# QKV and rotary stage: the tail of the six-pair pipeline shared out anew between GpSimd, the Vector engine and the Scalar engine

A Trainium2 kernel in raw Bass, reviewed for correctness before it was run.

## The reference

~~~python
import numpy as np
import jax
import jax.numpy as jnp
def _softmax(x, axis=-1):
    return jax.nn.softmax(x, axis=axis)
def _gelu(x):
    return jax.nn.gelu(x, approximate=True)
def _silu(x):
    return jax.nn.silu(x)
def _sigmoid(x):
    return jax.nn.sigmoid(x)
def _layernorm(x, axis=-1, eps=1e-05):
    m = jnp.mean(x, axis=axis, keepdims=True)
    v = jnp.var(x, axis=axis, keepdims=True)
    return (x - m) / jnp.sqrt(v + eps)
def _scatter_add(tgt, idx, src, axis=0):
    return tgt.at[idx].add(src)
def _segment_sum(src, seg, n):
    return jax.ops.segment_sum(src, seg, n)
kernel_name = 'mk_prb_d2_jaxref_r8_9050da'
def setup_inputs(seed: int=0):
    np.random.seed(seed)
    _w = jnp.asarray
    def _L0_attn_setup():
        import jax, jax.numpy as jnp
        import numpy as np
        N_HEADS = 32
        N_KV_HEADS = 8
        DIM = 512
        HEAD_DIM = DIM // N_HEADS
        N_REP = N_HEADS // N_KV_HEADS
        ROPE_THETA = 10000.0
        def _apply_rope(x):
            seq = x.shape[2]
            hd = x.shape[-1]
            inv_freq = 1.0 / ROPE_THETA ** (jnp.arange(0, hd, 2, dtype=jnp.float32) / hd)
            angles = jnp.arange(seq, dtype=jnp.float32)[:, None] * inv_freq[None, :]
            cos = jnp.cos(angles)[None, None]
            sin = jnp.sin(angles)[None, None]
            x1 = x[..., 0::2]
            x2 = x[..., 1::2]
            r1 = x1 * cos - x2 * sin
            r2 = x1 * sin + x2 * cos
            return jnp.stack([r1, r2], axis=-1).reshape(x.shape)
        key = jax.random.key(seed)
        k1, k2, k3 = jax.random.split(key, 3)
        bs, seq = (1, 256)
        x = jax.random.normal(k1, (bs, seq, DIM), dtype=jnp.float32)
        w_qkv = jax.random.normal(k2, (DIM, HEAD_DIM * (N_HEADS + 2 * N_KV_HEADS)), dtype=jnp.float32) * 0.02
        w_o = jax.random.normal(k3, (N_HEADS * HEAD_DIM, DIM), dtype=jnp.float32) * 0.02
        return {'x': x, 'w_qkv': w_qkv, 'w_o': w_o}
    _L0_attn_in = _L0_attn_setup()
    def _L0_ffn_setup():
        import jax, jax.numpy as jnp
        import numpy as np
        B, S, H, I, R = (4, 32, 512, 1792, 4)
        def _anemll_linear(x, w, su, sv):
            w_eff = w * (su @ sv)
            return jnp.einsum('bsh,oh->bso', x, w_eff)
        key = jax.random.key(seed)
        ks = jax.random.split(key, 10)
        sd = 0.02
        return {'x': jax.random.normal(ks[0], (B, S, H), dtype=jnp.float32), 'gate_w': jax.random.normal(ks[1], (I, H), dtype=jnp.float32) * sd, 'gate_su': jax.random.normal(ks[2], (I, R), dtype=jnp.float32) * 0.5, 'gate_sv': jax.random.normal(ks[3], (R, H), dtype=jnp.float32) * 0.5, 'up_w': jax.random.normal(ks[4], (I, H), dtype=jnp.float32) * sd, 'up_su': jax.random.normal(ks[5], (I, R), dtype=jnp.float32) * 0.5, 'up_sv': jax.random.normal(ks[6], (R, H), dtype=jnp.float32) * 0.5, 'down_w': jax.random.normal(ks[7], (H, I), dtype=jnp.float32) * sd, 'down_su': jax.random.normal(ks[8], (H, R), dtype=jnp.float32) * 0.5, 'down_sv': jax.random.normal(ks[9], (R, I), dtype=jnp.float32) * 0.5}
    _L0_ffn_in = _L0_ffn_setup()
    def _L1_attn_setup():
        import jax, jax.numpy as jnp
        import numpy as np
        HDC_DIM = 512
        N_HEADS = 4
        HEAD_DIM = HDC_DIM // N_HEADS
        def _ste_sign(w):
            alpha = jnp.mean(jnp.abs(w), axis=-1, keepdims=True)
            hard = alpha * jnp.sign(w)
            hard = jnp.where(hard == 0, alpha, hard)
            return jax.lax.stop_gradient(hard - w) + w
        key = jax.random.key(seed)
        kx, kq, kk, kv = jax.random.split(key, 4)
        B, T = (4, 256)
        x = jax.random.normal(kx, (B, T, HDC_DIM), dtype=jnp.float32)
        bv_q = jax.random.normal(kq, (N_HEADS, HEAD_DIM), dtype=jnp.float32) * 0.02
        bv_k = jax.random.normal(kk, (N_HEADS, HEAD_DIM), dtype=jnp.float32) * 0.02
        bv_v = jax.random.normal(kv, (N_HEADS, HEAD_DIM), dtype=jnp.float32) * 0.02
        return {'x': x, 'bv_q': bv_q, 'bv_k': bv_k, 'bv_v': bv_v}
    _L1_attn_in = _L1_attn_setup()
    def _L1_ffn_setup():
        import jax, jax.numpy as jnp
        import numpy as np
        DIM = 512
        HID = 1376
        R = 16
        SCALING = 32.0 / 16.0
        def _lora_linear(x, w, a, b):
            base = jnp.einsum('bsd,od->bso', x, w)
            low = jnp.einsum('bsr,or->bso', jnp.einsum('bsd,rd->bsr', x, a), b)
            return base + low * SCALING
        key = jax.random.key(seed)
        ks = jax.random.split(key, 10)
        s_in = 1.0 / np.sqrt(DIM)
        s_hid = 1.0 / np.sqrt(HID)
        return {'x': jax.random.normal(ks[0], (4, 256, DIM), jnp.float32), 'w1': jax.random.normal(ks[1], (HID, DIM), jnp.float32) * s_in, 'w3': jax.random.normal(ks[2], (HID, DIM), jnp.float32) * s_in, 'w2': jax.random.normal(ks[3], (DIM, HID), jnp.float32) * s_hid, 'lora_A1': jax.random.normal(ks[4], (R, DIM), jnp.float32) * s_in, 'lora_B1': jax.random.normal(ks[5], (HID, R), jnp.float32) * 0.02, 'lora_A3': jax.random.normal(ks[6], (R, DIM), jnp.float32) * s_in, 'lora_B3': jax.random.normal(ks[7], (HID, R), jnp.float32) * 0.02, 'lora_A2': jax.random.normal(ks[8], (R, HID), jnp.float32) * s_hid, 'lora_B2': jax.random.normal(ks[9], (DIM, R), jnp.float32) * 0.02}
    _L1_ffn_in = _L1_ffn_setup()
    _d = {'L0_attn_x': _L0_attn_in['x'], 'L0_attn_w_qkv': _L0_attn_in['w_qkv'], 'L0_attn_w_o': _L0_attn_in['w_o'], 'L0_ffn_gate_w': _L0_ffn_in['gate_w'], 'L0_ffn_gate_su': _L0_ffn_in['gate_su'], 'L0_ffn_gate_sv': _L0_ffn_in['gate_sv'], 'L0_ffn_up_w': _L0_ffn_in['up_w'], 'L0_ffn_up_su': _L0_ffn_in['up_su'], 'L0_ffn_up_sv': _L0_ffn_in['up_sv'], 'L0_ffn_down_w': _L0_ffn_in['down_w'], 'L0_ffn_down_su': _L0_ffn_in['down_su'], 'L0_ffn_down_sv': _L0_ffn_in['down_sv'], 'L1_attn_bv_q': _L1_attn_in['bv_q'], 'L1_attn_bv_k': _L1_attn_in['bv_k'], 'L1_attn_bv_v': _L1_attn_in['bv_v'], 'L1_ffn_w1': _L1_ffn_in['w1'], 'L1_ffn_w3': _L1_ffn_in['w3'], 'L1_ffn_w2': _L1_ffn_in['w2'], 'L1_ffn_lora_A1': _L1_ffn_in['lora_A1'], 'L1_ffn_lora_B1': _L1_ffn_in['lora_B1'], 'L1_ffn_lora_A3': _L1_ffn_in['lora_A3'], 'L1_ffn_lora_B3': _L1_ffn_in['lora_B3'], 'L1_ffn_lora_A2': _L1_ffn_in['lora_A2'], 'L1_ffn_lora_B2': _L1_ffn_in['lora_B2']}
    _x0 = _d['L0_attn_x']
    _d['L0_attn_x'] = jax.random.normal(jax.random.fold_in(jax.random.key(seed), 1), (2, 512, 512), dtype=_x0.dtype)
    del _x0
    return _d
def reference(L0_attn_x, L0_attn_w_qkv, L0_attn_w_o, L0_ffn_gate_w, L0_ffn_gate_su, L0_ffn_gate_sv, L0_ffn_up_w, L0_ffn_up_su, L0_ffn_up_sv, L0_ffn_down_w, L0_ffn_down_su, L0_ffn_down_sv, L1_attn_bv_q, L1_attn_bv_k, L1_attn_bv_v, L1_ffn_w1, L1_ffn_w3, L1_ffn_w2, L1_ffn_lora_A1, L1_ffn_lora_B1, L1_ffn_lora_A3, L1_ffn_lora_B3, L1_ffn_lora_A2, L1_ffn_lora_B2):
    def _L0_attn_ref(x, w_qkv, w_o):
        import jax, jax.numpy as jnp
        import numpy as np
        N_HEADS = 32
        N_KV_HEADS = 8
        DIM = 512
        HEAD_DIM = DIM // N_HEADS
        N_REP = N_HEADS // N_KV_HEADS
        ROPE_THETA = 10000.0
        def _apply_rope(x):
            seq = x.shape[2]
            hd = x.shape[-1]
            inv_freq = 1.0 / ROPE_THETA ** (jnp.arange(0, hd, 2, dtype=jnp.float32) / hd)
            angles = jnp.arange(seq, dtype=jnp.float32)[:, None] * inv_freq[None, :]
            cos = jnp.cos(angles)[None, None]
            sin = jnp.sin(angles)[None, None]
            x1 = x[..., 0::2]
            x2 = x[..., 1::2]
            r1 = x1 * cos - x2 * sin
            r2 = x1 * sin + x2 * cos
            return jnp.stack([r1, r2], axis=-1).reshape(x.shape)
        bs, seq, _ = x.shape
        qkv = x @ w_qkv
        q_sz = N_HEADS * HEAD_DIM
        kv_sz = N_KV_HEADS * HEAD_DIM
        xq = qkv[..., :q_sz].reshape(bs, seq, N_HEADS, HEAD_DIM).transpose(0, 2, 1, 3)
        xk = qkv[..., q_sz:q_sz + kv_sz].reshape(bs, seq, N_KV_HEADS, HEAD_DIM).transpose(0, 2, 1, 3)
        xv = qkv[..., q_sz + kv_sz:].reshape(bs, seq, N_KV_HEADS, HEAD_DIM).transpose(0, 2, 1, 3)
        xq = _apply_rope(xq)
        xk = _apply_rope(xk)
        keys = jnp.repeat(xk, N_REP, axis=1)
        values = jnp.repeat(xv, N_REP, axis=1)
        scale = 1.0 / jnp.sqrt(jnp.float32(HEAD_DIM))
        scores = jnp.einsum('bhsd,bhtd->bhst', xq, keys) * scale
        causal = jnp.tril(jnp.ones((seq, seq), dtype=bool))[None, None]
        scores = jnp.where(causal, scores, -jnp.inf)
        probs = jax.nn.softmax(scores, axis=-1)
        out = jnp.einsum('bhst,bhtd->bhsd', probs, values)
        out = out.transpose(0, 2, 1, 3).reshape(bs, seq, N_HEADS * HEAD_DIM)
        return out @ w_o
    def _L0_ffn_ref(x, gate_w, gate_su, gate_sv, up_w, up_su, up_sv, down_w, down_su, down_sv):
        import jax, jax.numpy as jnp
        import numpy as np
        B, S, H, I, R = (4, 32, 512, 1792, 4)
        def _anemll_linear(x, w, su, sv):
            w_eff = w * (su @ sv)
            return jnp.einsum('bsh,oh->bso', x, w_eff)
        a = _anemll_linear(x, gate_w, gate_su, gate_sv)
        b = _anemll_linear(x, up_w, up_su, up_sv)
        d = jax.nn.silu(a) * b
        return _anemll_linear(d, down_w, down_su, down_sv)
    def _L1_attn_ref(x, bv_q, bv_k, bv_v):
        import jax, jax.numpy as jnp
        import numpy as np
        HDC_DIM = 512
        N_HEADS = 4
        HEAD_DIM = HDC_DIM // N_HEADS
        def _ste_sign(w):
            alpha = jnp.mean(jnp.abs(w), axis=-1, keepdims=True)
            hard = alpha * jnp.sign(w)
            hard = jnp.where(hard == 0, alpha, hard)
            return jax.lax.stop_gradient(hard - w) + w
        B, T, D = x.shape
        H, HD = (N_HEADS, HEAD_DIM)
        scale = HD ** (-0.5)
        q_bind = _ste_sign(bv_q)
        k_bind = _ste_sign(bv_k)
        v_bind = _ste_sign(bv_v)
        xh = x.reshape(B, T, H, HD)
        Q = xh * q_bind
        K = xh * k_bind
        V = xh * v_bind
        scores = jnp.einsum('bthd,bshd->bhts', Q, K) * scale
        causal = jnp.tril(jnp.ones((T, T), dtype=bool))
        attn = jnp.where(causal, jax.nn.sigmoid(scores * 4.0), 0.0)
        out = jnp.einsum('bhts,bshd->bthd', attn, V)
        return out.reshape(B, T, D)
    def _L1_ffn_ref(x, w1, w3, w2, lora_A1, lora_B1, lora_A3, lora_B3, lora_A2, lora_B2):
        import jax, jax.numpy as jnp
        import numpy as np
        DIM = 512
        HID = 1376
        R = 16
        SCALING = 32.0 / 16.0
        def _lora_linear(x, w, a, b):
            base = jnp.einsum('bsd,od->bso', x, w)
            low = jnp.einsum('bsr,or->bso', jnp.einsum('bsd,rd->bsr', x, a), b)
            return base + low * SCALING
        h1 = _lora_linear(x, w1, lora_A1, lora_B1)
        h3 = _lora_linear(x, w3, lora_A3, lora_B3)
        g = jax.nn.silu(h1) * h3
        return _lora_linear(g, w2, lora_A2, lora_B2)
    x = L0_attn_x
    xn = _layernorm(x, axis=-1)
    x = x + _L0_attn_ref(xn, L0_attn_w_qkv, L0_attn_w_o) + _L0_ffn_ref(xn, L0_ffn_gate_w, L0_ffn_gate_su, L0_ffn_gate_sv, L0_ffn_up_w, L0_ffn_up_su, L0_ffn_up_sv, L0_ffn_down_w, L0_ffn_down_su, L0_ffn_down_sv)
    xn = _layernorm(x, axis=-1)
    x = x + _L1_attn_ref(xn, L1_attn_bv_q, L1_attn_bv_k, L1_attn_bv_v) + _L1_ffn_ref(xn, L1_ffn_w1, L1_ffn_w3, L1_ffn_w2, L1_ffn_lora_A1, L1_ffn_lora_B1, L1_ffn_lora_A3, L1_ffn_lora_B3, L1_ffn_lora_A2, L1_ffn_lora_B2)
    return x
_drawn_inputs = setup_inputs
def setup_inputs(seed=0):
    import zlib
    import numpy as np
    out = dict(_drawn_inputs(seed))
    spreads = {}
    factors = {}
    for name, (base, spread) in spreads.items():
        noise = np.random.default_rng([zlib.crc32(name.encode()), seed]).standard_normal(out[name].shape)
        drawn = base * np.exp(spread * noise) if base else spread * noise
        out[name] = jnp.asarray(drawn.astype(out[name].dtype))
    for name, factor in factors.items():
        out[name] = (out[name] * factor).astype(out[name].dtype)
    return out
~~~

## The kernel before

This version passed the check below.

Parts that the change does not touch are left out, as marked.

~~~python
import concourse.bass as bass
from concourse import mybir
from contextlib import ExitStack
import numpy as np
F32 = mybir.dt.float32
F32R = mybir.dt.float32r
ALU = mybir.AluOpType
ACT = mybir.ActivationFunctionType
AXX = mybir.AxisListType.X
P = 128
B, S, D = 2, 512, 512
T = B * S
NT = T // P
NJ = S // P
NC = D // P
HEADS, KV, HD = 32, 8, 16
REP = HEADS // KV
FR = HD // 2
GROUPS = B * KV
STK = 3 * HD + 1
H1 = 4
EPS = 1e-5
NEG = -1.0e30
QW = (HEADS + 2 * KV) * HD
CH0, CH1 = 1792 // P, 11
STEPS = 16 * CH0
# ... lines 27 to 37 left out
class Norm:
    def __init__(self, nc, ctx, tag, src, dst, need, bank, ident, xT_hi, xT_lo, side="left"):
        sb = lambda n, s, d=F32: ctx.enter_context(nc.sbuf_tensor(f"{tag}_{n}", s, d, side=side))
        sem = lambda n: nc.alloc_semaphore(f"{tag}_{n}")
        self.src, self.dst, self.need, self.bank = src, dst, need, bank
        self.stats = sb("stats", [P, NT, 6])
        self.mv = sb("mv", [P, NT, 2])
        self.std = sb("std", [P, NT])
        self.rstd = sb("rstd", [P, NT])
        self.ident, self.xT_hi, self.xT_lo = ident, xT_hi, xT_lo
# ... lines 48 to 55 left out
    def dve_stats(self, dve, t):
        dve.wait_ge(*self.need(t))
        dve.bn_stats(self.stats[:, t, :], self.src[:, t, :]).then_inc(self.raw, 1)
        dve.wait_ge(self.raw, t + 1)
        dve.bn_aggr(self.mv[:, t, :], self.stats[:, t, :]).then_inc(self.stat, 1)
    def act_std(self, act, t):
        act.wait_ge(self.stat, t + 1)
        act.activation(self.std[:, t:t + 1], self.mv[:, t, 1:2], ACT.Sqrt, bias=EPS, scale=1.0).then_inc(self.stdd, 1)
    def dve_norm(self, dve, t):
        dve.wait_ge(self.stdd, t + 1)
        dve.reciprocal(self.rstd[:, t:t + 1], self.std[:, t:t + 1]).then_inc(self.rst, 1)
        dve.wait_ge(self.rst, t + 1)
        dve.tensor_scalar(self.dst[:, t, :], self.src[:, t, :], self.mv[:, t, 0:1], self.rstd[:, t:t + 1],
                          ALU.subtract, ALU.mult).then_inc(self.normed, 1)
    def pe_transpose(self, pe, t, bank_used_by):
        pe.wait_ge(self.normed, t + 1)
# ... lines 72 to 80 left out
    def dve_lo(self, dve, t):
        dve.wait_ge(self.hi, t + 1)
        dve.tensor_tensor(self.xT_lo[:, :, t * P:(t + 1) * P], self.bank(t)[:, :].rearrange("p (c s) -> p c s", c=NC),
                          f32(self.xT_hi[:, :, t * P:(t + 1) * P]), ALU.subtract).then_inc(self.lo, 1)
def stack_hi(act, stack, raw, cols, loaded, value, done):
    act.wait_ge(loaded, value)
    act.activation(stack[:, cols], raw[:, cols], ACT.Copy).then_inc(done, 1)
def stack_lo(dve, stack, raw, left, right, hi_done, value, done):
    dve.wait_ge(hi_done, value)
    for rows, cols in ((slice(64, 96), left), (slice(32, 64), right)):
        if cols.stop > cols.start:
            dve.tensor_tensor(stack[rows, cols], raw[rows, cols], f32(stack[rows, cols]), ALU.subtract).then_inc(done, 1)
class Up:
    def __init__(self, nc, ctx, tag, n, combine, banks, w_dram, xT_hi, xT_lo, lr, hid, early):
        sb = lambda nm, s, d=F32: ctx.enter_context(nc.sbuf_tensor(f"{tag}_{nm}", s, d))
        sem = lambda nm: nc.alloc_semaphore(f"{tag}_{nm}")
# ... lines 97 to 147 left out
    def pool_lo(self, pool, o, k):
        pool.wait_ge(self.whi, 2 * o + k + 1)
        pool.tensor_tensor(self.half(self.w_lo[:, o % 2], k), self.half(self.w_eff, k), f32(self.half(self.w_hi[:, o % 2], k)),
                           ALU.subtract).then_inc(self.wlo, 1)
    def pe_product(self, pe, o, b, k, c):
        more = o + 1 < self.n
# ... lines 154 to 195 left out
    def act_tanh(self, act, o, b):
        act.wait_ge(self.mm, 4 * o + 2 * b + 1)
        if o >= 1:
            act.wait_ge(self.u, 2 * (o - 1) + b + 1)
        act.activation(self.th[:, b, :], self.product_bank(o, b, 0)[:, :], ACT.Tanh, scale=0.5).then_inc(self.tanh, 1)
    def dve_gate(self, dve, o, b):
        dve.wait_ge(self.tanh, 2 * o + b + 1)
        if o >= 1:
            dve.wait_ge(self.h, 2 * (o - 1) + b + 1)
        dve.scalar_tensor_tensor(out=self.ut[:, b, :], in0=self.th[:, b, :], scalar=1.0,
                                 in1=self.product_bank(o, b, 0)[:, :], op0=ALU.add, op1=ALU.mult).then_inc(self.u, 1)
    def dve_hidden(self, dve, o, b):
        dve.wait_ge(self.mm, 4 * o + 2 * b + 2)
# ... lines 209 to 213 left out
class Down:
    AHEAD = 3
    def __init__(self, nc, ctx, tag, n, combine, bank, w_dram, lr, hid, ends, early, small, acc, between=0):
        sb = lambda nm, s, d=F32: ctx.enter_context(nc.sbuf_tensor(f"{tag}_{nm}", s, d))
        sem = lambda nm: nc.alloc_semaphore(f"{tag}_{nm}")
# ... lines 219 to 266 left out
    def dve_wlo(self, dve, o):
        if o in self.lo_home:
            dve.wait_ge(*self.lo_home[o])
        dve.wait_ge(self.whi, o + 1)
        dve.tensor_tensor(self.low(o), self.w_eff[:, :], f32(self.w_hi[:, o, :]), ALU.subtract).then_inc(self.wlo, 1)
    def act_hhi(self, act, b, o):
        k = self.n * b + o
# ... lines 274 to 281 left out
    def pool_hlo(self, pool, b, o):
        k = self.n * b + o
        pool.wait_ge(self.hhi, k + 1)
        pool.tensor_tensor(self.h_lo[:, k % 2, :], self.hid[:, o, b * S:(b + 1) * S], f32(self.h_hi[:, k % 2, :]),
                           ALU.subtract).then_inc(self.hlo, 1)
    def pe_chunk(self, pe, b, o):
        k = self.n * b + o
# ... lines 289 to 321 left out
def qkv_stage(nc, e, d, att):
    with ExitStack() as ctx:
        sb = lambda n, s, dt=F32: ctx.enter_context(nc.sbuf_tensor(n, s, dt))
        sem = lambda n: nc.alloc_semaphore(n)
# ... lines 326 to 334 left out
        sb("stacks_kept", [P, 10 * D])
        prod = sb("rope_products", [P, 2, 4, S])
        rot = sb("rope_sum", [P, 2, 2, S])
        cos, sin = e.cos, e.sin
        x_loaded = [sem(f"x_loaded{t}") for t in range(NJ)] + [sem("x_second_batch_loaded")] * NJ
# ... lines 340 to 343 left out
        lr_in, lr_hi = sem("lr0_loaded"), e.lr0_hi
        lr_lo, products, stored = e.lr0_lo, e.rope_products, e.rope_stored
        w_hi_ready, w_lo_ready, w_lo_last = sem("wqkv_hi_ready"), sem("wqkv_lo_ready"), sem("wqkv_lo_last_ready")
        v_mm, v_rows, v_ones = sem("v_mm"), sem("v_rows_copied"), sem("v_ones")
        v_row = w_raw[:, :, :].rearrange("p c n -> p (c n)")[:, 4 * S:6 * S].rearrange("p (b s) -> p b s", b=B)
        pair_mm, summed, hi_ready, lo_ready = sem("pair_mm"), sem("rope_summed"), sem("rope_hi_ready"), sem("rope_lo_ready")
        up = att.up
        IDENTITY_PRODUCTS = (2, 3, 2, 7)
        pairs = [(0, 0), (0, 1), (0, 2), (1, 1), (1, 2), (1, 0)]
        rows = [KV * FR, P, P]
        cols = [None, ((P, 2 * P), (3 * P, 4 * P)), ((2 * P, 3 * P), (4 * P, 5 * P))]
        def half_of(n, part):
            bank = 2 * (n % 2)
            return e.bank[bank][KV * FR * part:KV * FR * (part + 1), :] if pairs[n][1] == 0 else e.bank[bank + part][:, :]
        def sync(sp):
            sp.dma_start(e.ident[:, :], d["ident"]).then_inc(e.ident_in, 16)
            for t in range(NJ):
                sp.dma_start(x_sb[:, t, :], d["x"][t * P:(t + 1) * P, :]).then_inc(x_loaded[t], 16)
            for c in range(NC):
                sp.dma_start(w_raw[:, c, :], d["w_qkv"][c * P:(c + 1) * P, :]).then_inc(w_loaded[c], 16)
            sp.dma_start(x_sb[:, NJ:, :], d["x"][S:].rearrange("(t p) n -> p t n", p=P)).then_inc(x_loaded[NJ], 16)
            sp.dma_start(cos[:, :], d["cos"]).then_inc(consts, 16)
            sp.dma_start(sin[:, :], d["sin"]).then_inc(consts, 16)
            sp.dma_start(lr_raw[:, :], d["lr0"]).then_inc(lr_in, 16)
            sp.dma_start(e.mask[:, :], d["mask"]).then_inc(e.mask_in, 16)
            for o in range(2):
                sp.dma_start(e.up0_raw[0][:, o], d["w_gate_up0"][o]).then_inc(e.up0_raw[1][o], 16)
            def store_pair(n):
                b, k = pairs[n]
                sp.wait_ge(lo_ready, n + 1)
                dst = [e.k_hi, e.k_lo] if k == 0 else [e.q_hi, e.q_lo]
                h0, nh = (0, KV) if k == 0 else (16 * (k - 1), 16)
                for part, src in enumerate((rot_hi, rot_lo)):
                    for r in range(2):
                        sp.dma_start(dst[part][b, r, :, h0:h0 + nh, :].rearrange("f h s -> h f s"),
                                     f32(src[n][0:rows[k], r, :])).then_inc(stored[n % 2], 16)
            for n in range(3):
                store_pair(n)
            sp.wait_ge(stored[0], 128)
            sp.wait_ge(stored[1], 64)
            att.load_stack(sp, 0)
            store_pair(3)
            att.load_stack(sp, 1)
            store_pair(4)
            att.load_stack(sp, 2)
            store_pair(5)
        def gpsimd(pool):
            for b in range(B):
                pool.memset(e.v[:, b], 1.0).then_inc(v_ones, 1)
            pool.wait_ge(w_hi_ready, 1)
            pool.tensor_tensor(w_lo[:, :, 0:P], w_raw[:, :, 0:P], f32(w_hi[:, :, 0:P]), ALU.subtract).then_inc(w_lo_ready, 1)
            for c in range(NC - 1):
                pool.wait_ge(w_hi_ready, c + 2)
                pool.tensor_tensor(w_lo[:, c, P:], w_raw[:, c, P:], f32(w_hi[:, c, P:]), ALU.subtract).then_inc(w_lo_ready, 1)
            def rest(n):
                R = rows[pairs[n][1]]
                pool.wait_ge(hi_ready, n + 1)
                if n == 2:
                    pool.wait_ge(stored[0], 64)
                if n == 5:
                    pool.wait_ge(lo_ready, 5)
                pool.tensor_tensor(rot_lo[n][0:R], rot[0:R, n % 2], f32(rot_hi[n][0:R]), ALU.subtract).then_inc(lo_ready, 1)
            for n, (b, k) in enumerate(pairs):
                pool.wait_ge(products, 4 * (n + 1))
                if n >= 2:
                    pool.wait_ge(lo_ready, n - 1)
                R = rows[k]
                pool.tensor_tensor(rot[0:R, n % 2, 0, :], prod[0:R, n % 2, 0, :], prod[0:R, n % 2, 1, :],
                                   ALU.subtract).then_inc(summed, 1)
                pool.tensor_tensor(rot[0:R, n % 2, 1, :], prod[0:R, n % 2, 2, :], prod[0:R, n % 2, 3, :],
                                   ALU.add).then_inc(summed, 1)
                if 1 <= n <= 3:
                    rest(n - 1)
                if n == 2:
                    pool.wait_ge(lo_ready, 2)
                    att.key_ones(pool)
                if n == 3:
                    for k in range(2):
                        up.pool_lo(pool, 0, k)
            rest(5)
        def scalar(act):
            def split_keys():
                for c in range(NC):
                    act.wait_ge(w_loaded[c], 16)
                act.activation(w_hi[:, :, 0:P], w_raw[:, :, 0:P], ACT.Copy).then_inc(w_hi_ready, 1)
            norm.act_std(act, 0)
            norm.act_std(act, 1)
            norm.act_std(act, 2)
            norm.act_hi(act, 0)
            norm.act_std(act, 3)
            norm.act_hi(act, 1)
            norm.act_hi(act, 2)
            split_keys()
            norm.act_hi(act, 3)
            for c in range(NC):
                act.activation(w_hi[:, c, P:], w_raw[:, c, P:], ACT.Copy).then_inc(w_hi_ready, 1)
            for t in range(NJ, NT):
                norm.act_std(act, t)
            act.wait_ge(v_ones, B)
            def copy_rows(b):
                act.wait_ge(v_mm, b + 1)
                act.activation(v_row[:, b, :], e.bank[6 + b][:, :], ACT.Copy).then_inc(v_rows, 1)
            def place_values(b):
                act.wait_ge(norm.transposed, NT + b + 1)
                act.activation(e.v[:, b, :, :, 0:HD],
                               e.bank[6 + b][:, :].rearrange("p (j g x) -> p j g x", j=NJ, g=KV), ACT.Copy).then_inc(e.v_out, 1)
            for t in range(NJ, NT):
                norm.act_hi(act, t)
            for n, (b, k) in enumerate(pairs):
                if n == 1:
                    stack_hi(act, e.lr0, lr_raw, slice(0, LR0_FIRST), lr_in, 16, lr_hi)
                if n == 2:
                    copy_rows(0)
                if n == 3:
                    place_values(0)
                    for factor in range(2):
                        up.act_hi(act, 0, factor)
                if n == 4:
                    copy_rows(1)
                act.wait_ge(summed, 2 * (n + 1))
                if 2 <= n <= 4:
                    act.wait_ge(stored[n % 2], 64 * (n // 2))
                act.activation(rot_hi[n][0:rows[k]], rot[0:rows[k], n % 2], ACT.Copy).then_inc(hi_ready, 1)
                if n == 4:
                    place_values(1)
        def vector(dve):
            norm.dve_stats(dve, 0)
            for t in range(1, NJ):
                norm.dve_stats(dve, t)
                norm.dve_norm(dve, t - 1)
            norm.dve_norm(dve, NJ - 1)
            for t in range(NJ):
                norm.dve_lo(dve, t)
            for t in range(NJ, NT):
                norm.dve_stats(dve, t)
            dve.wait_ge(w_hi_ready, NC + 1)
            dve.tensor_tensor(w_lo[:, NC - 1, P:], w_raw[:, NC - 1, P:], f32(w_hi[:, NC - 1, P:]), ALU.subtract).then_inc(w_lo_last, 1)
            for t in range(NJ, NT):
                norm.dve_norm(dve, t)
            dve.wait_ge(consts, 32)
            def rest(n):
                R = rows[pairs[n][1]]
                dve.wait_ge(hi_ready, n + 1)
                dve.wait_ge(lo_ready, n)
                dve.tensor_tensor(rot_lo[n][0:R], rot[0:R, n % 2], f32(rot_hi[n][0:R]), ALU.subtract).then_inc(lo_ready, 1)
            for n, (b, k) in enumerate(pairs):
                dve.wait_ge(pair_mm, n + 1)
                if n >= 2:
                    dve.wait_ge(summed, 2 * (n - 1))
                R = rows[k]
                scale = 1.0 if k == 0 else HD ** -0.5
                for m, (src, table) in enumerate(((0, cos), (1, sin), (0, sin), (1, cos))):
                    dve.scalar_tensor_tensor(out=prod[0:R, n % 2, m, :], in0=half_of(n, src),
                                             scalar=scale, in1=table[0:R, :], op0=ALU.mult,
                                             op1=ALU.mult).then_inc(products, 1)
                if n == 1:
                    for t in range(NJ, NT):
                        norm.dve_lo(dve, t)
                if n == 2:
                    stack_lo(dve, e.lr0, lr_raw, slice(0, D), slice(D, LR0_FIRST), lr_hi, 1, lr_lo)
                if n == 3:
                    for k in range(2):
                        up.dve_combine(dve, 0, k)
                if n == 4:
                    rest(3)
            rest(4)
        def tensor(pe):
            pe.wait_ge(e.ident_in, 16)
            def pair(n):
                b, k = pairs[n]
                if n >= 2:
                    pe.wait_ge(products, 4 * (n - 1))
                for r in range(1 if k == 0 else 2):
                    own = slice(0, P) if k == 0 else slice(*cols[k][r])
                    for c in range(NC):
                        if (n, r) == (1, 0) and c < NC - 1:
                            pe.wait_ge(w_lo_ready, c + 2)
                        if (n, r) == (1, 0) and c == NC - 1:
                            pe.wait_ge(w_lo_last, 1)
                        last = three_pass(pe, e.bank[2 * (n % 2) + r][:, :], w_hi[:, c, own], w_lo[:, c, own],
                                          e.xT_hi[:, c, b * S:(b + 1) * S], e.xT_lo[:, c, b * S:(b + 1) * S],
                                          c == 0, c == NC - 1)
                last.then_inc(pair_mm, 1)
            def value_rows(b):
                own = slice(5 * P, 6 * P)
                for c in range(NC):
                    last = three_pass(pe, e.bank[6 + b][:, :], w_hi[:, c, own], w_lo[:, c, own],
                                      e.xT_hi[:, c, b * S:(b + 1) * S], e.xT_lo[:, c, b * S:(b + 1) * S], c == 0, c == NC - 1)
                last.then_inc(v_mm, 1)
            def turn_values(b):
                pe.wait_ge(v_rows, b + 1)
                for j in range(NJ):
                    last = pe.transpose(e.bank[6 + b][:, j * P:(j + 1) * P], v_row[:, b, j * P:(j + 1) * P], e.ident[:, :])
                last.then_inc(norm.transposed, 1)
            def identity_products(count):
                for _ in range(count):
                    pe.matmul(e.bank[0][:, 0:P], e.ident[:, :], e.ident[:, :], start=True, stop=True)
            identity_products(14)
            for t in range(NJ):
                norm.pe_transpose(pe, t, -1)
                identity_products(IDENTITY_PRODUCTS[t])
            pe.wait_ge(norm.lo, NJ)
            pe.wait_ge(w_lo_ready, 1)
            pair(0)
            pair(1)
            for t in range(NJ, NT):
                norm.pe_transpose(pe, t, t - NJ)
            pair(2)
            pe.wait_ge(norm.lo, NT)
            value_rows(0)
            pair(3)
            turn_values(0)
            pe.wait_ge(lr_lo, 2)
            for factor in range(2):
                up.pe_factor(pe, 0, factor)
            pair(4)
# ... lines 560 to 563 left out
class Ring:
    def __init__(self, banks, first):
        self.banks, self.order, self.done, self.first = banks, {}, [], first
    def place(self, unit, sem, value):
        self.order[unit] = len(self.done)
        self.done.append((sem, value))
    def bank(self, unit):
        return self.banks[self.order[unit] % len(self.banks)]
    def free(self, pe, unit):
        n = self.order[unit] - len(self.banks)
        pe.wait_ge(*(self.done[n] if n >= 0 else self.first[n]))
class UpInRing(Up):
# ... lines 576 to 599 left out
LEAD, EVERY = 4, 3
MAX_PIECES = [(3, h, 1) for h in range(4)] + [(2, h, 1) for h in range(4)] + [(1, 0, 2), (1, 2, 2), (0, 0, 4)]
MAX_END = [1, 2, 3, 4, 5, 6, 7, 8, 10, 12, 16]
MAX_BURST = [(0, 2), (2, 5), (5, 8), (8, 11)]
KEY_PIECES = [(j, i) for i in (3, 2, 1, 0) for j in range(i + 1)]
KEY_BURST = [(0, 2), (2, 5), (5, 8), (8, 10)]
KEYS = len(KEY_PIECES)
BLOCK_OF = {(j, i): sum(NJ - m for m in range(j)) + i - j for j, i in KEY_PIECES}
HIGH_AT, LOW_AT = 3, 1
BURSTS = 4 * (GROUPS + 1)
# ... lines 610 to 621 left out
DOWN_FACTOR = {211: 0, 214: 1, 217: 2}
DOWN_COMBINE, DOWN_HI, DOWN_LO = {212: 0, 215: 1, 218: 2}, {213: 0, 216: 1, 219: 2}, {213: 0, 216: 1, 219: 2}
HIDDEN_HI, HIDDEN_LO = {214: 0, 217: 1}, {215: 0, 218: 1}
def attention_stage(nc, e, d):
    with ExitStack() as ctx:
        sb = lambda n, s, dt=F32: ctx.enter_context(nc.sbuf_tensor(n, s, dt))
        sem = lambda n: nc.alloc_semaphore(n)
# ... lines 629 to 647 left out
        LOADS = 16 * 6
# ... lines 649 to 676 left out
        def load_stack(sp, g):
# ... lines 678 to 687 left out
            qs = lambda x: x[:, REP * kv:REP * (kv + 1), :]
            for part, (q, k) in enumerate(((qh, kh), (qh, kl), (ql, kh))):
                at = slice(r + part * HD, r + (part + 1) * HD)
                sp.dma_start(f32(qst[at, slot, :, :]), qs(q)).then_inc(stk[g % 4], 16)
# ... lines 692 to 704 left out
        def sync(sp):
# ... lines 706 to 708 left out
            for step in range(STEPS):
                if factor_before(step - 1) and factor_before(step - 1)[1] == 1:
# ... lines 711 to 715 left out
                    if o == 4:
                        sp.wait_ge(e.lr0_lo, 2 + len(LR0_REST))
                        sp.dma_start(lrd_raw, d["lrd0"]).then_inc(e.lrd0_in, 16)
                    if o >= CH0 - 1:
# ... lines 720 to 800 left out
        def vector(dve):
            def maxima(g, p):
# ... lines 803 to 807 left out
                for n in range(nh):
                    own = wide.bank(("maxima", g, p))[:, n * w:(n + 1) * w]
                    dve.tensor_tensor_reduce(out=own, in0=own,
                                             in1=e.mask[:, S - w:S], scale=1.0, scalar=NEG, op0=ALU.add, op1=ALU.max,
                                             accum_out=rmax[:, i, h + n:h + n + 1]).then_inc(reduced, 1)
            def negate(g, half):
# ... lines 814 to 847 left out
        def tensor(pe):
            def max_scores(g, p):
# ... lines 850 to 852 left out
                K = slice(r, r + STK - 1)
# ... lines 854 to 868 left out
            def key_scores(g, p):
# ... lines 870 to 876 left out
                K = slice(r, r + STK)
# ... lines 878 to 891 left out
            for step in range(STEPS):
                if step == 16:
                    pe.wait_ge(e.lr0_lo, 2 + len(LR0_REST))
                if step == min(DOWN_FACTOR):
                    pe.wait_ge(lrd_lo, len(LRD0_PARTS))
                if step in DOWN_FACTOR:
                    e.down0.pe_factor(pe, DOWN_FACTOR[step])
# ... lines 899 to 924 left out
def down0_stage(nc, e, d, attention, small):
    with ExitStack() as ctx:
        sb = lambda n, s, dt=F32: ctx.enter_context(nc.sbuf_tensor(n, s, dt))
        sem = lambda n: nc.alloc_semaphore(n)
# ... lines 929 to 949 left out
        UNITS = [(b, c) for b in range(B) for c in range(NC)]
# ... lines 951 to 956 left out
        BIND_STEPS = 8
        norm = e.norm1
        def sync(sp):
# ... lines 960 to 968 left out
            for o in range(4, CH0):
                down.sp_load(sp, o)
                if o == 5:
# ... lines 972 to 978 left out
                    sp.dma_start(sel_raw[:, :, :], d["head_rows"]).then_inc(sel_in, 16)
                if 6 <= o < 6 + len(UNITS):
                    load_att(o - 6)
            for c in range(NC):
# ... lines 983 to 985 left out
            sp.dma_start(e.lr1_right[:, :], d["lr1"][:, D:LR1_FIRST]).then_inc(e.lr1_in, 16)
            sp.wait_ge(bc_mm, len(UNITS))
            sp.dma_start(e.den[0:96, 0:D], d["lr1"][:, 0:D]).then_inc(e.lr1_in, 16)
            sp.wait_ge(wo_lo_s, 2)
# ... lines 990 to 997 left out
        def gpsimd(pool):
            def att_low(n):
                b, c = UNITS[n]
                pool.wait_ge(a_hi_s, n + 1)
                pool.tensor_tensor(a_lo[:, n % 2, :], att[:, b, c, :], f32(a_hi[:, n % 2, :]), ALU.subtract).then_inc(a_lo_s, 1)
            for o in range(2, CH0):
                down.pool_hlo(pool, 0, o)
# ... lines 1005 to 1057 left out
        def vector(dve):
# ... lines 1059 to 1064 left out
            for o in range(down.AHEAD, CH0):
# ... lines 1066 to 1071 left out
                if o == 8:
                    dve.wait_ge(rden_hi, 1)
                    for b in range(B):
                        low = slice((2 * b + 1) * HEADS, (2 * b + 2) * HEADS)
                        dve.tensor_tensor(rden[low, :], den[low, :], f32(rden[low, :]), ALU.subtract).then_inc(rden_s, 1)
                down.dve_wlo(dve, o)
                if o >= CH0 - 3:
                    normalise(o - CH0 + 3)
            normalise(NC - 1)
            for c in range(NC):
                dve.wait_ge(wo_hi_s, c + 1)
                dve.tensor_tensor(wo_lo[:, c, :], down.w_raw[:, (CH0 + c) % 4, :], f32(wo_hi[:, c, :]),
                                  ALU.subtract).then_inc(wo_lo_s, 1)
                normalise(NC + c)
            steps = [0]
# ... lines 1087 to 1091 left out
            step(dve.tensor_scalar(sign[:, :], bv[:, :], 0.0, 2.0, ALU.is_ge, ALU.mult))
            step(dve.tensor_scalar(sign[:, :], sign[:, :], -1.0, None, ALU.add))
            step(dve.tensor_tensor(bind[:, :], bv[:, :], sign[:, :], ALU.mult))
            step(dve.reduce_sum(alpha[:, :], bind[:, :], axis=AXX))
            step(dve.tensor_scalar(bind[:, :], sign[:, :], alpha[:, 0:1], None, ALU.mult))
            step(dve.tensor_scalar(bind[:, :], bind[:, :], 1.0 / P, None, ALU.mult))
            step(dve.tensor_tensor(bind[:, :], bind[:, :], bv[:, :], ALU.subtract))
            step(dve.tensor_tensor(bind[:, :], bind[:, :], bv[:, :], ALU.add))
            dve.wait_ge(b_t, 1)
            step(dve.tensor_copy(cols[:, :], e.bank[6][:, 0:2 * 32]))
            step(dve.tensor_tensor(e.qk[:, :], cols[:, 0:H1], cols[:, 32:32 + H1], ALU.mult))
            def total(t):
                dve.wait_ge(down.full, t + 1)
                dve.tensor_tensor(res[:, t, :], res[:, t, :], down.acc(t)[:, :], ALU.add).then_inc(e.sum0, 1)
            dve.wait_ge(res_in, 16)
            for t in range(NJ):
# ... lines 1108 to 1114 left out
        def tensor(pe):
# ... lines 1116 to 1123 left out
            for b in range(B):
# ... lines 1125 to 1130 left out
                for c in range(NC):
                    if b == 0 and c >= 1 and NC + c + 1 < len(UNITS):
                        broadcast(NC + c + 1)
                    n = NC * b + c
# ... lines 1135 to 1145 left out
                if b == 0:
                    pe.wait_ge(att_n, len(UNITS))
                    pe.wait_ge(bstep, BIND_STEPS)
                    pe.transpose(e.bank[6][:, 0:64], bind[0:64, :], e.ident[0:64, 0:64]).then_inc(b_t, 1)
# ... lines 1150 to 1153 left out
U_STEPS = 22
SCORES_AT = [0, 4, 8, 12]
TANH_AT, MASK_AT, HI_AT, LO_AT = 1, 2, 3, 4
VALUES1_AT = [6, 10, 14, 18]
ROWS_AT, TURN_AT = 19, 21
# ... lines 1159 to 1164 left out
def layer1_stage(nc, e, d, outer):
    with ExitStack() as ctx:
        sb = lambda n, s, dt=F32: ctx.enter_context(nc.sbuf_tensor(n, s, dt))
        sem = lambda n: nc.alloc_semaphore(n)
        norm, units = e.norm1, [(b, h) for b in range(B) for h in range(H1)]
        NL = D + 2 * CH1 * P
        FIRST = LR1_FIRST
        TRANSPOSE_AT, SPLIT_AT = {1: NJ, 2: NJ + 1, 3: NJ + 2, 5: NJ + 3}, {2: NJ, 3: NJ + 1, 4: NJ + 2, 6: NJ + 3}
        with ExitStack() as before_hidden:
            lr_raw = before_hidden.enter_context(nc.sbuf_tensor("lr1_raw", [96, NL], F32))
        e.hid1 = outer.enter_context(nc.sbuf_tensor("hidden1", [P, CH1, T], F32))
        lr1 = sb("lr1", [96, NL], F32R)
        up = Up(nc, ctx, "up1", CH1, (ALU.mult, 2.0, ALU.add), e.bank[0:3] + e.bank[7:8], d["w_gate_up1"], e.xT_hi, e.xT_lo, lr1, e.hid1,
                e.up1_raw)
        lr_in, lr_hi, lr_lo = sem("lr1_loaded"), sem("lr1_hi"), sem("lr1_lo")
# ... lines 1180 to 1199 left out
        def dve_key(dve, n):
# ... lines 1201 to 1203 left out
            if n >= 1:
                dve.wait_ge(k_lo_s, n)
            dve.tensor_tensor(xk[:, :], f32(e.xT_hi[:, h, tok]), f32(e.xT_lo[:, h, tok]), ALU.add).then_inc(x_sum, 1)
            dve.wait_ge(x_sum, n + 1)
            dve.tensor_scalar(xk[:, :], xk[:, :], e.qk[:, h:h + 1], None, ALU.mult).then_inc(k_s, 1)
# ... lines 1209 to 1213 left out
        def dve_key_lo(dve, n):
            dve.wait_ge(k_hi_s, n + 1)
            dve.tensor_tensor(xk_lo[:, n % 2, :], xk[:, :], f32(xk_hi[:, n % 2, :]), ALU.subtract).then_inc(k_lo_s, 1)
        def pool_value(pool, n):
            b, h = units[n]
# ... lines 1219 to 1229 left out
        def dve_value_lo(dve, n):
            dve.wait_ge(v_hi_s, n + 1)
            dve.scalar_tensor_tensor(out=v_lo[:, n % 2], in0=vt[:, :, :], scalar=0.5, in1=f32(v_hi[:, n % 2]),
                                     op0=ALU.mult, op1=ALU.subtract).then_inc(v_lo_s, 1)
        def pe_scores(pe, n, j):
            b, h = units[n]
# ... lines 1236 to 1243 left out
        def act_tanh(act, n, j):
            m = NJ * n + j
            act.wait_ge(sc_mm, m + 1)
            if m >= 2:
                act.wait_ge(a_lo_s, m - 1)
            act.activation(th[:, m % 2, 0:width(j)], e.bank[3 + m % 2][:, 0:width(j)], ACT.Tanh,
                           scale=2.0 * P ** -0.5).then_inc(th_s, 1)
        def pool_mask(pool, n, j):
# ... lines 1252 to 1262 left out
        def dve_weight_lo(dve, n, j):
            m = NJ * n + j
            dve.wait_ge(a_hi_s, m + 1)
            dve.scalar_tensor_tensor(out=a_lo[:, m % 2, 0:width(j)], in0=th[:, m % 2, 0:width(j)], scalar=1.0,
                                     in1=f32(a_hi[:, m % 2, 0:width(j)]), op0=ALU.add, op1=ALU.subtract).then_inc(a_lo_s, 1)
        def pe_values(pe, n, j):
            m = NJ * n + j
# ... lines 1270 to 1286 left out
        def dve_add(dve, n):
            b, h = units[n]
            dve.wait_ge(turned, n + 1)
            own = e.acc[:, b * NJ:(b + 1) * NJ, h * P:(h + 1) * P]
            dve.tensor_tensor(own, own, e.bank[6][:, :].rearrange("p (i s) -> p i s", i=NJ), ALU.add).then_inc(acc_s, 1)
        def sync(sp):
            sp.dma_start(lr_raw[:, FIRST:], d["lr1"][:, FIRST:]).then_inc(lr_in, 16)
# ... lines 1294 to 1300 left out
        def gpsimd(pool):
# ... lines 1302 to 1304 left out
            for o in range(CH1):
                for r in range(16):
# ... lines 1307 to 1310 left out
                    for j in range(NJ):
                        if s == SCORES_AT[j] + MASK_AT:
                            pool_mask(pool, n, j)
                    if s == 16 and n + 1 < len(units):
                        pool_value(pool, n + 1)
        def scalar(act):
# ... lines 1317 to 1327 left out
            for o in range(CH1):
                for r in range(16):
# ... lines 1330 to 1343 left out
                    if s == ROWS_AT:
                        act_rows(act, n)
                    if s == 17 and n + 1 < len(units):
                        act_key(act, n + 1)
                    if s == 19 and n + 1 < len(units):
                        act_value(act, n + 1)
                    if step in DOWN1_HI:
# ... lines 1351 to 1353 left out
        def vector(dve):
            dve.wait_ge(lr_hi, 1)
            dve.tensor_tensor(lr1[64:96, 0:D], e.den[64:96, 0:D], f32(lr1[64:96, 0:D]), ALU.subtract).then_inc(lr_lo, 1)
            dve.wait_ge(lr_hi, 2)
            dve.tensor_tensor(lr1[32:64, D:FIRST], e.lr1_right[32:64, :], f32(lr1[32:64, D:FIRST]),
                              ALU.subtract).then_inc(lr_lo, 1)
            norm.dve_lo(dve, 0)
            norm.dve_lo(dve, 1)
# ... lines 1362 to 1373 left out
            for o in range(CH1):
                for r in range(16):
# ... lines 1376 to 1388 left out
                    for j in range(NJ):
                        if s == SCORES_AT[j] + LO_AT:
                            dve_weight_lo(dve, n, j)
                    if n + 1 < len(units):
                        if s == 15:
                            dve_key(dve, n + 1)
# ... lines 1395 to 1403 left out
        def tensor(pe):
# ... lines 1405 to 1408 left out
            for o in range(CH1):
                for r in range(16):
# ... lines 1411 to 1419 left out
                    if 16 * o + r == min(DOWN1_FACTOR):
                        pe.wait_ge(lr_lo, 3 + len(LRD1_PARTS))
                    if 16 * o + r in DOWN1_FACTOR:
                        e.down1.pe_factor(pe, DOWN1_FACTOR[16 * o + r])
# ... lines 1424 to 1440 left out
        stage.before_down = dict(
            hidden=up.h, factor_free={0: (up.u, 2 * CH1 - 3), 1: (up.h, 2 * CH1 - 3), 2: (up.u, 2 * CH1 - 1), 3: (acc_s, len(units))},
            hi_home={0: (up.wlo, 2 * CH1), 3: (up.mm, 4 * CH1)}, lo_home={8: (pv_mm, NJ * len(units))},
            bank_free={0: (th_s, NJ * len(units) - 1), 1: (th_s, NJ * len(units)), 2: (up.h, 2 * CH1 - 1), 3: (rows_s, len(units)),
                       4: (up.u, 2 * CH1), 5: (up.h, 2 * CH1)},
            added=(acc_s, len(units)))
        return stage
def down1_stage(nc, e, d, out, layer1):
    with ExitStack() as ctx:
        sem = lambda n: nc.alloc_semaphore(n)
        before = layer1.before_down
        down = e.down1 = Down1(nc, ctx, "down1", CH1, (ALU.mult, 2.0, ALU.add), e.bank, d["w_down1"], e.lrd1, e.hid1, True,
                               e.down1_raw, None, (3, 4, 1, 5, 2, 7, 0, 6), 36352 // 4)
        down.factor_free, down.hidden = before["factor_free"], before["hidden"]
        down.hi_home, down.lo_home, down.bank_free = before["hi_home"], before["lo_home"], before["bank_free"]
        layer1.up.down_factor_read = [(down.eff, 1), (down.eff, 2)]
        out_s, stored = sem("out_ready"), sem("stored")
        def sync(sp):
            for o in range(4, CH1):
                down.sp_load(sp, o)
            for t in range(NT):
                sp.wait_ge(out_s, t + 1)
                sp.dma_start(out[t * P:(t + 1) * P, :], e.acc[:, t, :]).then_inc(stored, 16)
            sp.wait_ge(stored, 16 * NT)
        def gpsimd(pool):
            for b in range(B):
# ... lines 1467 to 1476 left out
        def vector(dve):
# ... lines 1478 to 1481 left out
            for t in range(NT):
                dve.wait_ge(down.full, t + 1)
                dve.tensor_tensor(e.acc[:, t, :], e.acc[:, t, :], down.acc(t)[:, :], ALU.add).then_inc(out_s, 1)
        def tensor(pe):
            for b in range(B):
# ... lines 1487 to 1489 left out
def build(nc, d, out):
    e = Env()
    with ExitStack() as ctx:
        def holder(stack, side):
            return lambda n, s, dt=F32: stack.enter_context(nc.sbuf_tensor(n, s, dt, side=side))
        sb = holder(ctx, "left")
        sem = lambda n: nc.alloc_semaphore(n)
        dram = lambda n, s: nc.dram_tensor(n, s, F32, kind="Internal").ap()
        e.bank = [ctx.enter_context(nc.psum_tensor(f"bank{n}", [P, 512], F32)) for n in range(8)]
# ... lines 1499 to 1613 left out
def _rope_tables():
    inv = (np.float32(1.0) / np.float32(10000.0) ** (np.arange(0, HD, 2, dtype=np.float32) / np.float32(HD))).astype(np.float32)
    angle = (np.arange(S, dtype=np.float32)[:, None] * inv[None, :]).astype(np.float32)
    rep = lambda a: np.ascontiguousarray(np.tile(a.astype(np.float32).T, (P // FR, 1)))
# ... lines 1618 to 1622 left out
def kernel(**inputs):
# ... lines 1624 to 1631 left out
    bind = np.zeros((96, P), np.float32)
    for n, name in enumerate(("q", "k", "v")):
        bind[32 * n:32 * n + H1] = i[f"L1_attn_bv_{name}"]
    cos, sin = _rope_tables()
# ... lines 1636 to 1663 left out
    d = {n: nc.dram_tensor(f"in_{n}", a.shape, mybir.dt.from_np(a.dtype), kind="ExternalInput").ap() for n, a in arrays.items()}
    out = nc.dram_tensor("out", (T, D), F32, kind="ExternalOutput").ap()
# ... lines 1666 to 1669 left out
~~~

## The change

The change shortens the end of the QKV stage. The rotary sums of the last key pair move from GpSimd to the Vector engine, which has just made their products, and the low part of pair 4 moves from the Vector engine to GpSimd in exchange. A small `Tanh` activation is issued once batch 1's values are placed, at n=4, so that the table switch is paid before the attention stage needs it. Waits on `lo_ready` and `stored[0]` are adjusted to the new owners.

~~~diff
--- before.py
+++ after.py
@@ -399,12 +399,13 @@
                 R = rows[pairs[n][1]]
                 pool.wait_ge(hi_ready, n + 1)
                 if n == 2:
                     pool.wait_ge(stored[0], 64)
-                if n == 5:
-                    pool.wait_ge(lo_ready, 5)
+                if n == 4:
+                    pool.wait_ge(lo_ready, 4)
+                    pool.wait_ge(stored[0], 128)
                 pool.tensor_tensor(rot_lo[n][0:R], rot[0:R, n % 2], f32(rot_hi[n][0:R]), ALU.subtract).then_inc(lo_ready, 1)
-            for n, (b, k) in enumerate(pairs):
+            for n, (b, k) in enumerate(pairs[:-1]):
                 pool.wait_ge(products, 4 * (n + 1))
                 if n >= 2:
                     pool.wait_ge(lo_ready, n - 1)
                 R = rows[k]
@@ -419,8 +420,9 @@
                     att.key_ones(pool)
                 if n == 3:
                     for k in range(2):
                         up.pool_lo(pool, 0, k)
+            rest(4)
             rest(5)
         def scalar(act):
             def split_keys():
                 for c in range(NC):
@@ -465,8 +467,9 @@
                     act.wait_ge(stored[n % 2], 64 * (n // 2))
                 act.activation(rot_hi[n][0:rows[k]], rot[0:rows[k], n % 2], ACT.Copy).then_inc(hi_ready, 1)
                 if n == 4:
                     place_values(1)
+                    act.activation(norm.std[:, 0:1], norm.mv[:, 0, 1:2], ACT.Tanh)
         def vector(dve):
             norm.dve_stats(dve, 0)
             for t in range(1, NJ):
                 norm.dve_stats(dve, t)
@@ -505,9 +508,13 @@
                     for k in range(2):
                         up.dve_combine(dve, 0, k)
                 if n == 4:
                     rest(3)
-            rest(4)
+            dve.wait_ge(lo_ready, len(pairs) - 2)
+            for m, op in enumerate((ALU.subtract, ALU.add)):
+                dve.wait_ge(products, 4 * len(pairs) - 2 + 2 * m)
+                dve.tensor_tensor(rot[0:rows[0], 1, m, :], prod[0:rows[0], 1, 2 * m, :], prod[0:rows[0], 1, 2 * m + 1, :],
+                                  op).then_inc(summed, 1)
         def tensor(pe):
             pe.wait_ge(e.ident_in, 16)
             def pair(n):
                 b, k = pairs[n]
~~~

## The check

The check is the build for the chip, then a run in the instruction-level simulator with its race detector on. The run must end, and the outputs must be finite and agree with the reference within bounds. The ways it can end:

A. it passes
B. a data race: two accesses to the same memory (SBUF, PSUM or DRAM) that nothing orders, a PSUM bank conflict among them
C. a semaphore race: a wait that different increments can meet, or an increment or clear that is not ordered with a wait and can change what the wait sees
D. deadlock or hang: instructions wait on each other for ever, whether the build finds the cycle, the simulator stops, or the run times out
E. NaN or inf turns up in an output or on the way
F. wrong values: finite, but they differ from the reference by more than the check allows
G. a read of memory that was never written or still holds another tile's data, or an access out of bounds
H. the build refuses the kernel: no space, an operand or instruction that the hardware rules do not allow, or a check of the builder such as low-precision accumulation
I. the chip stops the program with an error

## The review, before the run

**`summed` (least trust).** Before the change, GpSimd alone raised `summed`, two per pair. Now GpSimd raises it for pairs 0 to 4 (values 1 to 10) and the Vector engine raises it twice for pair 5. The Scalar engine reads the count by value: `act.wait_ge(summed, 2 * (n + 1))`, so 10 for pair 4 and 12 for pair 5. This is sound only if the Vector engine's increments follow GpSimd's ninth and tenth.

The waits ahead of the Vector engine's sums are these:
- In trip n=5, `dve.wait_ge(summed, 2 * (n - 1))` asks for 8, which is pair 3.
- `dve.wait_ge(pair_mm, 6)` comes from PE. The visible `pair(5)` waits only for `products` 16.
- `dve.wait_ge(lo_ready, len(pairs) - 2)` asks for 4. That is `rest(3)`, run by the Vector engine itself after `hi_ready` 4, which needs `summed` 8.
- The `products` waits, 22 and 24, are on the engine's own increments.

None of them requires GpSimd to have summed pair 4. GpSimd reaches that sum only after `rest(2)`, two `up.pool_lo` calls and `products` 20. From `summed` = 8, the two Vector increments can therefore make 10. The Scalar engine would then run the pair 4 high split on `rot[:, 0]` before GpSimd has written it.

In likely timing GpSimd comes first. After `products` 20 it has two 512-column sums, while the Vector engine still has `rest(3)`, four products and its own sums. That is luck in timing, not an edge. Waiting for `summed` 10 or `lo_ready` 5 before the Vector sums would close it.

The older code kept such cases apart deliberately. `w_lo_last` is separate from `w_lo_ready`, and the `lo_ready` waits in `rest` order increments from two engines. A detector that follows semaphore clocks should object here.

**`lo_ready`.** GpSimd raises 1 to 3, the Vector engine raises 4 after waiting for 3, and GpSimd raises 5 after `pool.wait_ge(lo_ready, 4)`. GpSimd raises 6 in its own order. Dropping the wait for 5 is safe because `rest(4)` and `rest(5)` now share an engine.

**`stored[0]`.** Each pair has four DMAs of 16, so 64 after pair 0 and 128 after pair 2. Pair 4's stores wait for `lo_ready` 5, which `rest(4)` itself produces. The wait for 128 is exact and protects the reused `rot_lo` slot.

**`rot`.** Pair 5 overwrites `rot[0:64, 1]`. Its earlier readers are the pair 3 high split and `rest(3)`, both covered by `hi_ready` 4 and `lo_ready` 4. Its earlier writer is covered by `summed` 8. `rest(5)` reads it after `hi_ready` 6, which needs `summed` 12, a value only all increments together can reach.

**`prod`.** The Vector reads of slots 0, 1 and then 2, 3 wait for `products` 22 and 24. These are the right counts (20 + 2, 20 + 4), so same-engine read-after-write is covered.

**Dummy `Tanh`.** It reads one finite `mv` column and rewrites `std[:, 0:1]`. The reciprocal that read that column lies behind the `normed`, transpose and `act_hi` chain. Overlap of `norm.std` with an early attention buffer cannot be excluded, because the allocation is not shown. That leaves some risk of a data race.

**Deadlock.** GpSimd's `rest(4)` needs pair 2's store, which needs `lo_ready` 3. `rest(5)` needs the Vector sums, which do not wait for GpSimd's tail. No cycle appears.

**Numerics and shapes.** The subtract and add use the same product slots as before. Rows are 64 for pair 5 and 128 for pair 4. Operands start at partition 0, in SBUF.

Chances: A 17%, B 8%, C 68%, D 2%, E 1%, F 2%, G 1%, H 1%, I 0%.

Forecast: C.

## The result

The version failed with a semaphore race.

~~~text
SemaphoreRace: DVE (I-1756) increments semaphore 176:rope_summed from 10 to 11 and is not ordered after Activation (I-724)'s wait for it >= 10, which can be met by Pool (I-397) (incremented it to 9), Pool (I-398) (incremented it to 10) and also by Pool (I-397) (incremented it to 9) and this update: on hardware the wait may pass after either.
~~~

## The repair

A later version passed the same check. Against the failing version:

~~~diff
--- before.py
+++ after.py
@@ -396,19 +396,18 @@
                 pool.wait_ge(w_hi_ready, c + 2)
                 pool.tensor_tensor(w_lo[:, c, P:], w_raw[:, c, P:], f32(w_hi[:, c, P:]), ALU.subtract).then_inc(w_lo_ready, 1)
             def rest(n):
                 R = rows[pairs[n][1]]
                 pool.wait_ge(hi_ready, n + 1)
                 if n == 2:
                     pool.wait_ge(stored[0], 64)
                 if n == 4:
                     pool.wait_ge(lo_ready, 4)
-                    pool.wait_ge(stored[0], 128)
                 pool.tensor_tensor(rot_lo[n][0:R], rot[0:R, n % 2], f32(rot_hi[n][0:R]), ALU.subtract).then_inc(lo_ready, 1)
             for n, (b, k) in enumerate(pairs[:-1]):
                 pool.wait_ge(products, 4 * (n + 1))
                 if n >= 2:
                     pool.wait_ge(lo_ready, n - 1)
                 R = rows[k]
                 pool.tensor_tensor(rot[0:R, n % 2, 0, :], prod[0:R, n % 2, 0, :], prod[0:R, n % 2, 1, :],
                                    ALU.subtract).then_inc(summed, 1)
                 pool.tensor_tensor(rot[0:R, n % 2, 1, :], prod[0:R, n % 2, 2, :], prod[0:R, n % 2, 3, :],
@@ -504,18 +503,19 @@
                         norm.dve_lo(dve, t)
                 if n == 2:
                     stack_lo(dve, e.lr0, lr_raw, slice(0, D), slice(D, LR0_FIRST), lr_hi, 1, lr_lo)
                 if n == 3:
                     for k in range(2):
                         up.dve_combine(dve, 0, k)
                 if n == 4:
                     rest(3)
             dve.wait_ge(lo_ready, len(pairs) - 2)
+            dve.wait_ge(summed, 2 * len(pairs) - 2)
             for m, op in enumerate((ALU.subtract, ALU.add)):
                 dve.wait_ge(products, 4 * len(pairs) - 2 + 2 * m)
                 dve.tensor_tensor(rot[0:rows[0], 1, m, :], prod[0:rows[0], 1, 2 * m, :], prod[0:rows[0], 1, 2 * m + 1, :],
                                   op).then_inc(summed, 1)
         def tensor(pe):
             pe.wait_ge(e.ident_in, 16)
             def pair(n):
                 b, k = pairs[n]
                 if n >= 2:
~~~

## Which parts matter

Each of these was run through the same check:

- only the part of the repair at lines 405 to 405 (from `pool.wait_ge(stored[0], 128)`) of the failing version: failed with a semaphore race, as before
- only the part of the repair at lines 513 to 513 (from `for m, op in enumerate((ALU.subtract, ALU.add)):`) of the failing version: passed the check

## Why

**The fault.** The change gives the count `summed` a second producer whose increments nothing orders after GpSimd's tenth. GpSimd's loop is cut to `pairs[:-1]`, so GpSimd raises `summed` twice for each of pairs 0 to 4, up to 10. The two sums of pair 5 now run on the Vector engine, which raises the same semaphore through `op).then_inc(summed, 1)`.

The Scalar engine reads the count by value. `act.wait_ge(summed, 2 * (n + 1))` asks for 10 at n=4, where 10 is meant to say that GpSimd has finished both halves of `rot[:, 0]` for pair 4. That wait is Activation (I-724). Pool (I-397) and (I-398) are pair 4's subtract and add, which take the count to 9 and 10. DVE (I-1756) takes it from 10 to 11, so it is the first Vector sum, m=0.

**Why nothing orders them.** From trip n=5 up to that sum the Vector engine has these visible waits:
- `summed` at 8, from `dve.wait_ge(summed, 2 * (n - 1))` at n=5, which covers pairs 0 to 3;
- `pair_mm` at 6;
- `lo_ready` at 4, which its own `rest(3)` raises;
- `products` at 22, its own increments.

None of them needs GpSimd's tenth increment. With I-397 done the count is 9, and either I-398 or I-1756 can make it 10. Those are the two sets the tool prints. If the Vector update makes it 10, the Scalar engine splits `rot[:, 0]` while GpSimd's add half may not be written.

In the simulated run the update went "from 10 to 11", so GpSimd happened to come first. The detector objected to the missing edge.

**The repair.** The line that removes the fault is `dve.wait_ge(summed, 2 * len(pairs) - 2)`, a wait for 10, placed before the Vector sums. Run alone, that part passed. The Vector engine can then add the eleventh only after both GpSimd sums, so 10 has one meaning again. The Vector increment need not come after the Scalar wait. Here it is enough that it comes after every increment meant to meet that wait. This is a cure, because the missing order between the two engines is really supplied.

Deleting `pool.wait_ge(stored[0], 128)` has nothing to do with the fault. Run alone, it failed with the same race. The deleted wait was redundant: at n=4 the Scalar engine runs `act.wait_ge(stored[n % 2], 64 * (n // 2))`, which is `stored[0]` at 128, before the activation that raises `hi_ready` to 5. GpSimd's `rest(4)` already waits for `hi_ready` 5.

**Not settled.** The message does not show whether both Vector sums could run before even GpSimd's ninth. It names only sets that contain I-397, and some PE lines after `pair(4)`, the call of `pair(5)` among them, are left out. No run shows a wrong value, since the check stopped at the race. A separate semaphore for pair 5's sums, with the Scalar engine's wait for pair 5 moved to it, might be another cure (not run).

## On a chip

It could do harm on a chip: the Scalar engine could pass its wait at 10 and take the high part of pair 4's queries from a half of `rot[:, 0]` that GpSimd had not yet written, giving a wrong high part. GpSimd's `rest(4)`, which comes after its own add, subtracts that high part from the finished sums, so the low part would take up much of the difference; how far the queries would be off was not measured. This rests on the code and on the tool's words "on hardware the wait may pass after either", and on the Trainium skill's "Trainium Architecture — The Big Picture", which says that engines run in parallel and synchronise only through semaphores. The likely timing favours GpSimd, so the harm may be rare; none was measured.

## The review in hindsight

The review forecast C and named the cause. The deciding step was to list the waits ahead of the Vector sums and conclude "None of them requires GpSimd to have summed pair 4." It set that beside the Scalar engine's wait at 10, and its proposed wait for `summed` 10 is the line that passed.

One detail differs from the tool's message, though the code as printed allows it. "From `summed` = 8, the two Vector increments can therefore make 10" describes a different mix from the tool's, which is GpSimd's ninth plus one Vector update. Both come from the same missing edge, but the nearer case was not worked out.

The review also said that the wait for 128 on `stored[0]` "is exact and protects the reused `rot_lo` slot". The count is right, but the Scalar engine already waits for 128 before raising `hi_ready` to 5, and `rest(4)` waits for that. The wait was redundant, and the repair drops it.

## What to carry to other kernels

When part of a loop's work moves to another engine, list every semaphore it raises and every wait on those semaphores. A value may be used as a threshold only if the other engine's increments cannot stand in for the intended ones. Check that the new producer waits, before its first increment, for the count that the old producer's earlier increments reach; here, where all of the old producer's increments are meant to come first, one such wait removed the reported race. A run that counts in the intended order does not prove that the order is enforced, since this one went from 10 to 11 and still failed.
